# A change to a kernel

A Trainium2 kernel in raw Bass. Each change is traced through the code before it is run; then its result is given, and at the end why.

## The inputs

From the reference program:

~~~python
kernel_name = 'mk_audio_tower_d2_tok_audfeat1024_r4_10583d'
~~~

The reference program's inputs, by name, type and shape:

~~~text
x: float32 [64, 64, 256]
L0_tok_W1: float32 [1024, 256]
L0_tok_b1: float32 [256]
L0_tok_W2: float32 [256, 256]
L0_tok_b2: float32 [256]
L0_attn_w_q: float32 [256, 256]
L0_attn_w_k: float32 [256, 256]
L0_attn_w_v: float32 [256, 256]
L0_attn_w_o: float32 [256, 256]
L0_ffn_w_gate: float32 [256, 8]
L0_ffn_w_expert: float32 [256, 256]
L0_ffn_b_expert: float32 [256]
L1_attn_phazor_real: float32 [256]
L1_attn_phazor_imag: float32 [256]
L1_attn_phazor_init_real: float32 [256]
L1_attn_phazor_init_imag: float32 [256]
L1_attn_last_conv_real: float32 [256]
L1_attn_last_conv_imag: float32 [256]
L1_ffn_Wg: float32 [256, 8]
L1_ffn_W1: float32 [8, 256, 512]
L1_ffn_W2: float32 [8, 256, 512]
L1_ffn_W3: float32 [8, 512, 256]
~~~

## The kernel

This version passes the check below. Parts that the changes do not touch are left out, as marked.

~~~python
from contextlib import ExitStack
import concourse.bass as bass
from concourse import mybir
F32 = mybir.dt.float32
BF16 = mybir.dt.bfloat16
I32 = mybir.dt.int32
ALU = mybir.AluOpType
ACT = mybir.ActivationFunctionType
AX = mybir.AxisListType.X
def audio_tower_kernel(
    nc, x, W1, b1, W2, b2, w_q, w_k, w_v, w_o, w_gate, w_expert, b_expert,
    ph_re, ph_im, pi_re, pi_im, lc_re, lc_im, Wg, M1, M2, M3, out,
):
    P = 128
    B, V, T_IN = x.shape
    DM = W1.shape[1]
    CH = DM // P
    STRIDE = 8
# ... lines 19 to 21 left out
    TS = 4
    STEPS = TILES // TS
    SB = B // STEPS
    SN = TS * P
# ... lines 26 to 52 left out
    with ExitStack() as ctx:
# ... lines 54 to 79 left out
        b1c = sb("b1c", [P, CH])
# ... lines 81 to 111 left out
        VX_W = BT * TS * NH * VW
        W1s = part(M1s, VX_W, STRIDE * DM).rearrange("p (r d) -> p r d", r=STRIDE)
        h1T = part(M1s, VX_W + STRIDE * DM, CH * SN).rearrange("p (c n) -> p c n", c=CH)
# ... lines 115 to 190 left out
        psum = ctx.enter_context(nc.psum_tensor("psum", [P, 8, 512], F32))
        bank = [psum[:, i, :] for i in range(8)]
# ... lines 193 to 221 left out
        p_abs_sum, p_ternaryT, p_layer1, p_layer2, p_batch_in, p_xqT = (
            sem(n) for n in "p_abs_sum p_ternaryT p_layer1 p_layer2 p_batch_in p_xqT".split())
# ... lines 224 to 231 left out
        a_norm3, a_norm4, a_ternaryT, a_pad, a_hidden, a_xqT = (
            sem(n) for n in "a_norm3 a_norm4 a_ternaryT a_pad a_hidden a_xqT".split())
# ... lines 234 to 253 left out
        LAGS = range(6)
# ... lines 255 to 257 left out
        def _(sp):
# ... lines 259 to 266 left out
            for s in range(2):
                sp.dma_start(W1s[64 * s:64 * s + 64], w1_v[s]).then_inc(d_w1, 16)
# ... lines 269 to 313 left out
        def _(pool):
# ... lines 315 to 367 left out
            for slot in range(SLOTS_OF_STEPS):
                iA, iB, iC, iD, iN, iS = (step_of(slot, lag) for lag in LAGS)
                if iA == 0:
# ... lines 371 to 383 left out
                if iN is not None:
                    wait(pool, a_norm3, TS * iN)
# ... lines 386 to 466 left out
        def _(act):
# ... lines 468 to 475 left out
                if i == 0:
                    for r in range(RH):
                        a.activation(xr[:, 0, r], xin_r[:, 0, r], ACT.Copy).then_inc(a_plane, 1)
                    return
                wait(act, p_layer1, CH * (i - 1))
                a.activation(xr[:, i % 2, 0:RH], xin_r[:, i % 2, 0:RH], ACT.Copy).then_inc(a_sorted, 1)
            for n, v in enumerate((ph_re, ph_im, pi_re, pi_im, lc_re, lc_im)):
                act.dma_start(vec[:, n, :], v.rearrange("(c p) -> p c", p=P),
                              allow_slow_non_contiguous=True).then_inc(d_vec, 16)
            act.dma_start(b1c[:], b1.rearrange("(c p) -> p c", p=P), allow_slow_non_contiguous=True).then_inc(d_b, 16)
            act.dma_start(biases[:, 0, :], b2.partition_broadcast(P)).then_inc(d_b, 16)
            act.dma_start(biases[:, 1, :], b_expert.partition_broadcast(P)).then_inc(d_b, 16)
            pad(0)
            sort_x(0)
            act.wait_ge(v_exp, 1)
            a.activation(sv[:, 4, :], sv[:, 5, :], ACT.Exp, scale=-1.0).then_inc(a_decay, 1)
            act.wait_ge(d_b, 48)
            def exps(i, batches):
                for b in batches:
                    act.wait_ge(v_less_max, BT * i + b + 1)
                    a.activation(Eb[:, b % 2], Eb[:, b % 2], ACT.Exp).then_inc(a_exp, 1)
            def gate_exp(i):
                act.wait_ge(v_gate_in, i + 1)
                a.activation(r0[:, 3], r0[:, 2], ACT.Exp).then_inc(a_gate, 1)
            def norm(S, i, rows, ready, signal):
                act.wait_ge(ready, i + 1)
                for t in range(TS):
                    a.activation(rows[:, t, :], H[:, TS * i + t, :], ACT.Identity, bias=S["am"][:, t:t + 1],
                                 scale=S["rstd"][:, t:t + 1]).then_inc(signal, 1)
            def att_columns(i):
                act.wait_ge(p_oqT, i + 1)
                wait(act, p_proj, TS * i)
                a.activation(oqT[:].rearrange("p c n -> p (c n)"), bank[3].bitcast(BF16), ACT.Copy).then_inc(a_oqT, 1)
            def att_quant(i):
                act.wait_ge(v_att_scale, i + 1)
                for t in range(TS):
                    r = a.activation(O[i % 2][:, t, :], O[i % 2][:, t, :], ACT.Copy, bias=MAGIC,
                                     scale=SD["s"][:, t:t + 1])
                r.then_inc(a_att_quant, 1)
            def norm2_rows(i):
                act.wait_ge(v_norm2, i + 1)
                for t in range(TS):
                    a.activation(O[i % 2][:, t, :], H[:, TS * i + t, :], ACT.Identity, bias=SD["am"][:, t:t + 1],
                                 scale=SD["rstd"][:, t:t + 1]).then_inc(a_norm2, 1)
            def norm2_columns(i):
                act.wait_ge(p_norm2T, i + 1)
                a.activation(xT.rearrange("p c n -> p (c n)"), banks(0), ACT.Copy).then_inc(a_norm2T, 1)
            def expert_rows(i, tiles=range(TS)):
                wait(act, v_ffn_added, i)
                for t in tiles:
                    act.wait_ge(p_expert, TS * i + t + 1)
                    a.activation(EO[:, t, :], bank[6 + t % 2][:, 0:DE], ACT.Copy).then_inc(a_expert, 1)
            def keys_masked(i):
                act.wait_ge(v_qk, i + 1)
                kT = ktok[:, 1, :].rearrange("p (t n k) -> p t n k", t=TS, n=DBLK)
                for h in range(2):
                    r = a.activation(KT[:, :, :, 32 * h:32 * (h + 1)], kT, ACT.Copy, scale=head_mask[:, h:h + 1])
                r.then_inc(a_k_masked, 1)
            for slot in range(SLOTS_OF_STEPS):
                iA, iB, iC, iD, iN, iS = (step_of(slot, lag) for lag in LAGS)
                together = iB is not None and iD is not None
# ... lines 537 to 543 stand in the diff
                    if iC is not None and not together:
                        exps(iC, range(0, 2))
                    hidden(0)
                    if iA == 0:
                        hidden(1)
                    if iA + 1 < STEPS:
                        sort_x(iA + 1)
                if iN is not None and not (iN <= 1):
                    gate_exp(iN)
                if together:
                    act.wait_ge(v_norm1_in, together_of(iB))
                    wait(act, p_expert, TS * done(slot - 1, D_LAG))
                    wait(act, v_xq_rows, iB)
                    for t in range(TS):
                        r = a.activation(x1[:, t, :], H[:, TS * iB + t, :], ACT.Identity, bias=nm1[:, t:t + 1],
                                         scale=SB1["rstd"][:, t:t + 1])
                    r.then_inc(a_norm1, 1)
                    att_quant(iD)
                elif iD is not None:
                    att_quant(iD)
                if iN is not None and (iN <= 1):
                    gate_exp(iN)
                if iC is not None and (together or iA is None):
                    exps(iC, range(0, 2))
                if together:
                    act.wait_ge(v_scales, iB + 1)
                    for t in range(TS):
                        r = a.activation(x1[:, t, :], x1[:, t, :], ACT.Copy, bias=MAGIC, scale=SB1["s"][:, t:t + 1])
                    r.then_inc(a_in_quant, 1)
                def embed(i):
                    for k in range(2):
                        act.wait_ge(p_layer2, TS * i + 2 * (k + 1))
                        r = a.activation(H[:, TS * i + 2 * k:TS * i + 2 * k + 2, :].rearrange("p t d -> p (t d)"),
                                         bank[6 + k], ACT.Copy)
                    r.then_inc(a_embed, 1)
                if iA == 0:
                    embed(0)
                    for c in range(CH):
                        act.wait_ge(p_ternaryT, c + 1)
                        a.activation(WT[:, c].rearrange("p w d -> p (w d)"), bank[4 + c].bitcast(BF16), ACT.Copy
                                     ).then_inc(a_ternaryT, 1)
                if iD is not None:
                    att_columns(iD)
                if iB is not None:
                    act.wait_ge(p_xqT, iB + 1)
                    wait(act, p_qkv, TS * iB)
                    a.activation(xqT[:].rearrange("p c n -> p (c n)"), bank[4].bitcast(BF16), ACT.Copy).then_inc(a_xqT, 1)
                if iA is not None and iA > 0:
                    hidden(1)
                if iC is not None and iN is None:
                    exps(iC, range(2, BT))
                if iA is not None and iC is not None:
                    embed(iA)
                if iB is not None:
                    act.wait_ge(v_scales, iB + 1)
                    wait(act, v_qk, iB)
                    wait(act, d_vp, 16 * BT * TS * iB)
                    if iB == 0:
                        act.wait_ge(g_const, 19)
                    for t in range(TS):
                        act.wait_ge(p_qkv, TS * iB + t + 1)
                        qk = bank[(3, 5)[t % 2]]
                        a.activation(qtok[:, t, :], qk[:, 0:DM], ACT.Copy, scale=SB1["sw"][:, 0, t:t + 1])
                        a.activation(ktok[:, 0, DM * t:DM * (t + 1)], qk[:, DM:2 * DM], ACT.Copy,
                                     scale=SB1["sw"][:, 1, t:t + 1])
                        a.activation(vtok[:, t, :, 0:HD],
                                     bank[(2, 4)[t % 2]][:, 0:DM].rearrange("p (h d) -> p h d", d=HD),
                                     ACT.Copy, scale=SB1["sw"][:, 2, t:t + 1]).then_inc(a_qkv, 1)
                if iA is not None and iA > 0 and iC is None:
                    embed(iA)
                if iC is not None and iN is not None:
                    exps(iC, range(2, BT))
                if iN is not None:
                    wait(act, p_norm3T, iN)
                    norm(SE, iN, N3, v_norm3_in, a_norm3)
                    act.wait_ge(p_norm3T, iN + 1)
                    wait(act, v_state_re, iN)
                    wait(act, g_input_im, iN)
                    a.activation(xT3, banks(0), ACT.Copy).then_inc(a_norm3T, 1)
                if iD is not None:
                    wait(act, v_xq_rows, done(slot, B_LAG))
# ... lines 625 to 637 stand in the diff
                wait(act, p_logits, i)
                a.activation(x4T[i].rearrange("p c n -> p (c n)"), banks(0), ACT.Copy).then_inc(a_norm4T, 1)
            def table_rows(n):
                act.wait_ge(v_hot, n + 1)
                a.activation(tables[n][:, :, :, 1, :], in_slot[n], ACT.Copy, scale=row_p[:, 0:1]).then_inc(a_part, 1)
            def gap_exp(n, ts):
                act.wait_ge(v_logit_gap, n)
                a.activation(rs[:, 4, ts], rs[:, 3, ts], ACT.Exp).then_inc(a_pair_gate, 1)
            gate_exp(2)
            act.wait_ge(v_probsT, BT * STEPS)
            norm(SR, 0, X4[0], v_norm4_in, a_norm4)
            act.wait_ge(d_vp, 16 * BT * TS * STEPS)
            norm4_columns(0)
            att_quant(STEPS - 1)
            act.wait_ge(p_values, BT * STEPS)
            norm(SR, 1, X4[1], v_norm4_in, a_norm4)
            att_columns(STEPS - 1)
            norm4_columns(1)
            act.wait_ge(p_scores, BT * STEPS)
            norm(SE, 2, N3_of[2], v_norm3_in, a_norm3)
            norm2_rows(STEPS - 1)
            gap_exp(1, slice(0, EARLY))
            norm2_columns(STEPS - 1)
            act.wait_ge(p_norm3T, 3)
            act.wait_ge(v_state_re, 2)
            act.wait_ge(g_input_im, 2)
            a.activation(xT3, banks(4), ACT.Copy).then_inc(a_norm3T, 1)
            table_rows(0)
            expert_rows(STEPS - 1)
            def last_norm3():
                act.wait_ge(d_xs[0], 16)
                norm(SE, 3, N3_of[3], v_norm3_in, a_norm3)
            def last_norm3_columns():
                act.wait_ge(p_norm3T, STEPS)
                act.wait_ge(v_columns_read, 1)
                for c in range(CH):
                    r = a.activation(xT3[:, SN * c:SN * (c + 1)], bank[(1, 7)[c]], ACT.Copy)
                r.then_inc(a_norm3T, 1)
            def late_norm4(i):
                wait(act, p_logits, i)
                norm(SR, i, X4[i], v_norm4_in, a_norm4)
            def late_norm4_columns(i):
                act.wait_ge(p_norm4T, i + 1)
                act.wait_ge(p_logits, i)
                for c in range(CH):
                    r = a.activation(x4T[i][:, c, :], bank[(1, 7)[c]], ACT.Copy)
                r.then_inc(a_norm4T, 1)
            def slot_rows(j, u):
                act.wait_ge(p_slotT, j + 1)
                a.activation(xrT[:, u].rearrange("p c n -> p (c n)"), bank[0][:, 0:DM], ACT.Copy).then_inc(a_slotT, 1)
            def slot_silu(j, u):
                act.wait_ge(p_up_h, j + 1)
                a.activation(sil[:, u, :], bank[2], ACT.Silu).then_inc(a_silu, 1)
            def slot_act(j, u):
                act.wait_ge(p_actT, j + 1)
                a.activation(actT[:, u].rearrange("p c n -> p (c n)"), bank[4 + u], ACT.Copy).then_inc(a_actT, 1)
            def slot_out(j):
                act.wait_ge(p_down, j + 1)
                if j == 0:
                    act.wait_ge(v_gate_slot, 1)
# ... lines 698 to 738 left out
        def _(dve):
# ... lines 740 to 908 left out
            def minus_max_pair(i, b):
                found = [row_max(i, b), row_max(i, b + 1)]
                less_max(i, b, found[0])
                less_max(i, b + 1, found[1])
# ... lines 913 to 960 left out
            def expert_part(i, tiles):
                return [ln(v.scalar_tensor_tensor(H[:, TS * i + t_, :], EO[:, t_, 0:DM], rg[:, 5, t_:t_ + 1],
                                                  H[:, TS * i + t_, :], ALU.mult, ALU.add)) for t_ in tiles]
# ... lines 964 to 1066 left out
                                               SD["sw"][:, 0, t_:t_ + 1], hrow, ALU.mult, ALU.add)
                    if t_ < TS - 1:
                        added.append(ln(r))
                r.then_inc(v_att_added, 1)
                norm_stats(SD, lambda t_: H[:, TS * i + t_, :], added + [(v_att_added, i + 1)])
                ask_rstd(SD)
            def att_norm2(i):
                answered()
                if i >= NORM2_ACT:
                    minus_mean(SD, v_norm2)
                    return
                for t_ in range(TS):
                    r = v.tensor_scalar(O[i % 2][:, t_, :], H[:, TS * i + t_, :], SD["mv"][:, t_, 0:1],
                                        SD["rstd"][:, t_:t_ + 1], ALU.subtract, ALU.mult)
                r.then_inc(v_norm2, 1)
            def in_stats(i):
                dve.wait_ge(a_embed, i + 1)
                norm_stats(SB1, lambda t_: H[:, TS * i + t_, :])
                ask_rstd(SB1)
            def qk_turned(i):
                dve.wait_ge(a_qkv, TS * (i + 1))
                wait(dve, p_scores, BT * i)
                wait(dve, a_k_masked, i)
                if i == 0:
                    dve.wait_ge(p_ternaryT, CH)
                v.transpose(QT[:].rearrange("p t n k -> p (t n k)"), qtok[:].rearrange("p t d -> p (t d)"))
                v.transpose(ktok[:, 1, :], ktok[:, 0, :]).then_inc(v_qk, 1)
            def att_rows(i):
                dve.wait_ge(p_values, BT * (i + 1))
                wait(dve, p_norm2T, i - 1)
                HB = NH // 4
                rows = [bank[2 + k][:, 0:HB * TS * VW].rearrange("p (h t n) -> p h t n", h=HB, t=TS)
                        for k in range(4)]
                recs = [rec[:, :, HB * k:HB * (k + 1)].rearrange("p t (h a) -> p h t a", a=1) for k in range(4)]
                sums = [ln(v.reciprocal(recs[k], rows[k][:, :, :, HD:VW])) for k in range(4)]
                for k in range(4):
                    own(sums[k])
                    r = v.tensor_tensor(O[i % 2][:, :, HB * HD * k:HB * HD * (k + 1)].rearrange("p t (h d) -> p h t d", d=HD),
                                        rows[k][:, :, :, 0:HD], recs[k].to_broadcast([P, HB, TS, HD]), ALU.mult)
                r.then_inc(v_att_rows, 1)
                dve.wait_ge(v_att_rows, i + 1)
            for slot in range(SLOTS_OF_STEPS):
                iA, iB, iC, iD, iN, iS = (step_of(slot, lag) for lag in LAGS)
                if iD is not None:
                    Oi = O[iD % 2]
                if iB is not None:
                    if iB < 2:
                        in_stats(iB)
                    def batch_var():
                        answered()
                        ln(v.tensor_tensor(SB1["bs"][:, 1, :], SB1["mv"][:, :, 1], SB1["rstd"][:], ALU.mult))
                        own()
                        v.tensor_tensor(SB1["bs"][:, 0, :], SB1["bs"][:, 1, :], SB1["rstd"][:], ALU.mult
                                        ).then_inc(v_batch_in, 1)
                if iN is not None and not (iN <= 1):
                    top_expert(iN)
                together = iB is not None and iD is not None
                if iD is not None:
                    att_center(iD, inputs=together)
                    own()
# ... lines 1127 to 1136 stand in the diff
                if iB is not None:
                    if not together:
                        mean, r_ = SB1["mv"][:, :, 0], SB1["rstd"]
                        for t_ in range(TS):
                            ln(v.tensor_scalar(x1[:, t_, :], H[:, TS * iB + t_, :], mean[:, t_:t_ + 1],
                                               r_[:, t_:t_ + 1], ALU.subtract, ALU.mult))
                    dve.wait_ge(p_batch_in, iB + 1)
                    ask(v.tensor_scalar(SB1["bve"][:], bank[2][:, 0:TS], EPS, None, ALU.add))
                    wait(dve, a_qkv, TS * iB)
                    if together:
                        dve.wait_ge(a_norm1, together_of(iB))
                    own()
                    scales(SB1, x1[:], [(0, HD ** -0.5), (1, 1.0), (2, 1.0)], v_scales)
                    if not together:
                        dve.wait_ge(v_scales, iB + 1)
                        for t_ in range(TS):
                            ln(v.tensor_scalar(x1[:, t_, :], x1[:, t_, :], SB1["s"][:, t_:t_ + 1], MAGIC,
                                               ALU.mult, ALU.add))
                        own()
                if together:
                    att_quant(iD)
                    dve.wait_ge(a_in_quant, together_of(iB))
                if iB is not None:
                    wait(dve, p_xqT, iB)
                    v.tensor_scalar(xq[:], x1[:], MAGIC, 127.0, ALU.subtract, ALU.min).then_inc(v_xq_rows, 1)
                if iN is not None:
                    expert_added(iN, bank[6])
                if iS is not None:
                    if iS == 0:
                        dve.wait_ge(a_k_masked, STEPS)
                        dve.wait_ge(g_decay, 1 + CH)
                    state_re(iS)
                if iC is not None:
                    turn(iC, 0)
                    turn(iC, 1)
                    minus_max_pair(iC, 2)
                if iA is not None and iA + 1 < STEPS:
                    sort_x(iA + 1)
                if iB == 0:
                    ssm_tables()
                if iN is not None:
                    answered()
                    minus_mean(SE, v_norm3_in)
                if iD is not None:
                    att_added(iD)
                if iS is not None:
                    state_im(iS)
                if iC is not None:
                    turn(iC, 2)
                    turn(iC, 3)
                if iD is not None:
                    att_norm2(iD)
                values_first = iA is not None and iC is not None
                if values_first:
                    att_rows(iC)
                    att_stats(iC)
                    in_stats(iB + 1)
                if iB is not None:
                    qk_turned(iB)
                if iC == STEPS - 1:
                    state_turn(0)
                    state_re(1)
                if iC is not None and not values_first:
                    att_rows(iC)
                    att_stats(iC)
# ... lines 1202 to 1358 left out
            def slots_hot(which, tiles, n, s):
                v.tensor_tensor(in_slot[which], kt(s[:, :, 0:tiles], n),
                                slot_no[:, 0:n].rearrange("p (k t s) -> p k t s", k=1, t=1).to_broadcast([P, 2, tiles, n]),
                                ALU.is_equal).then_inc(v_hot, 1)
            def table_tiles(which, tiles, n):
                dve.wait_ge(v_hot, which + 1)
                v.tensor_tensor(tables[which][:, :, :, 0, :], in_slot[which], kt(tile_no[:, :, 0:tiles], n), ALU.mult
# ... lines 1366 to 1427 left out
            def gate_tables(which, tiles, n):
                if which > 0:
                    dve.wait_ge(d_xs[(1, STEPS - 1)[which - 1]], 16)
                for m in range(3):
                    r = v.tensor_tensor(gate_table[which][:, :, :, m, :], in_slot[which],
                                        kt(gate_part[:, m, :, 0:tiles], n), ALU.mult)
# ... lines 1434 to 1497 left out
                    more_blocks(bank[7][:, TS * E:(TS + 1) * E])
                    v.engine_nop().then_inc(v_ranked, 1)
                    more_positions(FIRST)
                    pair_slots(FIRST)
                if j == 5:
                    slots_hot(1, FIRST, MORE, slot_in)
                    table_tiles(1, FIRST, MORE)
                    rows_of(EARLY, TS)
                    rows_hot(2)
                    full_experts(1, FULL_EARLY, MORE)
                    more_used()
                if j == 6:
                    dve.wait_ge(p_table, 2)
                    token_of(bank[7], FULL_EARLY, MORE)
                    state_re(3)
                if j == 7:
                    state_im(3)
                    gates_of(2, slice(EARLY, FIRST))
                if j == 8:
                    state_turn(3)
                    gate_tables(1, FIRST, MORE)
                if j == 9:
                    slot_gates(1, FULL_EARLY, MORE, bank[4])
                    ssm_added(3, SR, [bank[1], bank[7]])
                if j == 10:
                    answered()
                    minus_mean(SR, v_norm4_in)
                if j == 11:
                    dve.wait_ge(p_logits, STEPS)
                    top_two(FIRST, TS, bank[7])
                if j == 12:
                    dve.wait_ge(p_places2, 3)
                    own(ranks(FIRST, TS, bank[1]))
                    rest_blocks(bank[1][:, TS * E:(TS + 1) * E])
                    positions(TILES, ALU.is_le, R_lim, R_at)
                if j == 13:
                    move_last(TILES)
                    pair_slots(TILES)
                    wrap_slots()
                    slots_hot(2, TILES, REST, far_slot)
                    table_tiles(2, TILES, REST)
                if j == 14:
                    rows_of(FIRST, TS)
                    rows_hot(3)
                    rest_experts()
                    dve.wait_ge(p_table, 3)
                    token_of(bank[1], FULL, REST)
                    rest_targets(bank[1], FULL, REST)
                if j == 15:
                    gates_of(3, slice(FIRST, TILES))
                    gate_tables(2, TILES, REST)
                if j == 16:
                    slot_gates(2, FULL, REST, bank[7])
            with dve.Fori(0, REST // 2) as t_:
                slot_gate(2 * t_ + FULL, 1)
                slot_gate(2 * t_ + FULL + 1, 0)
        @block.tensor
        def _(pe):
            mm = nc.tensor.matmul
            tr = nc.tensor.transpose
            def keep_busy(n, z):
# ... lines 1559 to 1564 stand in the diff
                    wait(pe, v_sorted, i)
                    wait(pe, a_embed, i)
                order = list(range(RH, STRIDE)) + list(range(RH))
                for n, r in list(enumerate(order))[lo:hi]:
                    if i == 0 and c == 0:
                        if r < RH:
                            pe.wait_ge(a_plane, r + 1)
                        else:
# ... lines 1573 to 1589 stand in the diff
                    mm(z, ones_b[:], bias3[:, 0, :], start=False, stop=True).then_inc(p_layer2, 1)
            def scores(i, slot, batches):
                pe.wait_ge(a_k_masked, i + 1)
                wait(pe, a_norm2T, done(slot - 1, D_LAG))
                wait(pe, a_norm3T, done(slot - 1, N_LAG))
                for b in batches:
                    wait(pe, v_less_max, BT * i + b - 1)
                    for n in range(DBLK):
                        for t in range(TS):
                            last = mm(bank[b % 2][32 * t:32 * t + 32, 64 * n:64 * n + 64],
                                      QT[32 * b:32 * b + 32, t, n, :], KT[32 * b:32 * b + 32, t, n, :],
                                      start=True, stop=True)
                    last.then_inc(p_scores, 1)
            def values(i, slot, batches):
                pe.wait_ge(d_vp, 16 * BT * TS * (i + 1))
                if slot < STEPS:
                    pe.wait_ge(a_xqT, slot)
                    pe.wait_ge(v_xq_rows, slot)
                    wait(pe, a_oqT, done(slot, D_LAG))
                else:
                    wait(pe, a_qkv, TS * done(slot, B_LAG))
                pe.wait_ge(v_probsT, BT * i + batches[-1] + 1)
                for h in range(NH):
                    w = TS * VW
                    for b in batches:
                        last = mm(bank[2 + h // 4][32 * b:32 * b + 32, w * (h % 4):w * (h % 4 + 1)],
                                  PT[:, b % 2, h, :], Vx[:, b, :, h, :], start=True, stop=True)
                last.then_inc(p_values, len(batches))
            def state_rows(i, z):
                pe.wait_ge(v_ssm_out, i + 1)
                for t in range(TS):
                    for c in range(CH):
                        last = tr(z[t // 2][:, DM * (t % 2) + P * c:DM * (t % 2) + P * (c + 1)],
                                  uR[i % 2][:, SN * c + P * t:SN * c + P * (t + 1)], ident[:])
                last.then_inc(p_ssm_rows, 1)
            def norm3_columns(i, z):
                for t in range(TS):
                    pe.wait_ge(a_norm3, TS * i + t + 1)
                    for c in range(CH):
                        last = tr(z[c][:, P * t:P * (t + 1)], N3_of[i][:, t, P * c:P * (c + 1)], ident[:])
                last.then_inc(p_norm3T, 1)
            def norm4_columns(i, z):
                for t in range(TS):
                    pe.wait_ge(a_norm4, TS * i + t + 1)
                    for c in range(CH):
                        last = tr(z[c][:, P * t:P * (t + 1)], X4[i][:, t, P * c:P * (c + 1)], ident[:])
                last.then_inc(p_norm4T, 1)
            def logits(i, z):
                pe.wait_ge(a_norm4T, i + 1)
                for t in range(TS):
                    for c in range(CH):
                        last = mm(z[:, E * t:E * (t + 1)], x4T[i][:, c, P * t:P * (t + 1)],
                                  Wgs[:, c, :], start=(c == 0), stop=(c == CH - 1))
                last.then_inc(p_logits, 1)
            def places0(i, to):
                pe.wait_ge(v_mask, i + 1)
                mk = mask_b[:]
                z = to[:, 0:TS * E].rearrange("p (t e) -> p t e", e=E)
                here = TS * i
                mm(z, tri_b[:], mk[:, here:here + TS, :], start=True, stop=False)
                for n in range(here):
                    mm(z, ones_b[:], mk[:, n:n + 1, :].to_broadcast([P, TS, E]), start=False, stop=False)
                for t in range(TS - 1):
                    last = mm(z[:, t + 1:TS, :], ones_b[:], mk[:, here + t:here + t + 1, :].to_broadcast([P, TS - 1 - t, E]),
                              start=False, stop=(t == TS - 2))
                last.then_inc(p_places, 1)
            def att_mean(i):
                pe.wait_ge(v_batch_att, i + 1)
                mm(bank[3][:, 0:2 * TS], batch_mean[:], SD["bs"][:].rearrange("p a t -> p (a t)"),
                   start=True, stop=True).then_inc(p_batch_att, 1)
            def att_columns(i):
                pe.wait_ge(v_oq_rows, i + 1)
                for c in range(CH):
                    for t in range(TS):
                        last = tr(bank[3].bitcast(BF16)[:, SN * c + P * t:SN * c + P * (t + 1)],
                                  oq[:, t, P * c:P * (c + 1)], ident_b[:])
                last.then_inc(p_oqT, 1)
            def att_proj(i):
                pe.wait_ge(a_oqT, i + 1)
                for t in range(TS):
                    for c in range(CH):
                        last = mm(bank[6 + t // 2][:, DM * (t % 2):DM * (t % 2 + 1)], oqT[:, c, P * t:P * (t + 1)],
                                  WT[:, c, 3, :], start=(c == 0), stop=(c == CH - 1))
                    last.then_inc(p_proj, 1)
# ... lines 1674 to 1681 left out
            def expert_rows(i, tiles=range(TS)):
                pe.wait_ge(a_norm2T, i + 1)
                pe.wait_ge(v_att_added, i + 1)
                for t in tiles:
                    wait(pe, a_expert, TS * i + t - 1)
                    z = bank[6 + t % 2]
                    mm(z[:, 0:DE], xT[:, 0, P * t:P * (t + 1)], WE[:, 0, :], start=True, stop=False)
                    mm(z[:, 0:DM], ones_b[:], bias3[:, 1, :], start=False, stop=False)
                    mm(z[:, 0:DE], xT[:, 1, P * t:P * (t + 1)], WE[:, 1, :], start=False, stop=True
                       ).then_inc(p_expert, 1)
            def batch_mean_in(i, slot):
                pe.wait_ge(v_batch_in, i + 1)
                wait(pe, v_att_rows, done(slot - 1, C_LAG))
                mm(bank[2][:, 0:TS], batch_mean[:], SB1["bs"][:, 0, :], start=True, stop=True).then_inc(p_batch_in, 1)
# ... lines 1696 to 1701 left out
                        last = tr(bank[4].bitcast(BF16)[:, SN * c + P * t:SN * c + P * (t + 1)],
                                  xq[:, t, P * c:P * (c + 1)], ident_b[:])
                last.then_inc(p_xqT, 1)
            def qkv(i, slot):
                pe.wait_ge(a_xqT, i + 1)
                if slot < STEPS:
                    wait(pe, v_att_rows, done(slot, C_LAG))
                else:
                    wait(pe, a_oqT, done(slot, D_LAG))
                pe.wait_ge(v_xq_rows, i + 1)
                for t in range(TS):
                    wait(pe, a_qkv, TS * i + t - 1)
                    for c in range(CH):
                        mm(bank[(3, 5)[t % 2]], xqT[:, c, P * t:P * (t + 1)],
                           WT[:, c, 0:2, :].rearrange("p w d -> p (w d)"), start=(c == 0), stop=(c == CH - 1))
                    for c in range(CH):
                        last = mm(bank[(2, 4)[t % 2]][:, 0:DM], xqT[:, c, P * t:P * (t + 1)],
                                  WT[:, c, 2, :], start=(c == 0), stop=(c == CH - 1))
                    last.then_inc(p_qkv, 1)
            layer1(0, 0)
            pe.wait_ge(g_const, 19)
            pe.wait_ge(v_abs_sum, 1)
            mm(bank[2][:, 0:4], ones[:], wsum[:], start=True, stop=True).then_inc(p_abs_sum, 1)
            layer1(0, 1)
            layer2(0)
            pe.wait_ge(v_ternary, 1)
            for c in range(CH):
                for w in range(4):
                    for o in range(CH):
                        last = tr(bank[4 + c].bitcast(BF16)[:, DM * w + P * o:DM * w + P * (o + 1)],
                                  wter[:, w, o, P * c:P * (c + 1)], ident_b[:])
                last.then_inc(p_ternaryT, 1)
            layer1(1, 0, 0, 4)
            batch_mean_in(0, 1)
            layer1(1, 0, 4)
            layer1(1, 1, 0, 3)
            in_columns(0)
            layer1(1, 1, 3)
            qkv(0, 1)
            layer2(1)
            layer1(2, 0, 0, 3)
            scores(0, 2, range(0, 2))
            layer1(2, 0, 3, 6)
            batch_mean_in(1, 2)
            layer1(2, 0, 6)
            scores(0, 2, range(2, BT))
            layer1(2, 1, 0, 2)
            in_columns(1)
            layer1(2, 1, 2)
            values(0, 2, range(0, 2))
            layer2(2)
            values(0, 2, range(2, BT))
            qkv(1, 2)
            layer1(3, 0, 0, 5)
            pe.wait_ge(v_att_rows, 1)
            pe.wait_ge(a_qkv, TS * 2)
            att_mean(0)
            layer1(3, 0, 5)
            scores(1, 3, range(0, 2))
            layer1(3, 1, 0, 2)
# ... lines 1762 to 1778 stand in the diff
            pe.wait_ge(a_qkv, TS * 3)
# ... lines 1780 to 1794 stand in the diff
                if iC is not None:
                    scores(iC, slot, range(2, BT))
                if iD is not None:
                    att_columns(iD)
                if iB is not None:
                    in_columns(iB)
                if iD is not None:
                    wait(pe, a_expert, TS * done(slot - 1, D_LAG))
                    wait(pe, v_kept, done(slot, N_LAG))
                    att_proj(iD)
                if iB is not None:
                    qkv(iB, slot)
                if iC is not None:
                    values(iC, slot, range(0, 2))
                if iN is not None:
                    wait(pe, v_less_max, BT * done(slot, C_LAG))
                    wait(pe, a_norm2T, done(slot - 1, D_LAG))
                    norm3_columns(iN, bank[0:2])
                if iC is not None:
                    values(iC, slot, range(2, BT))
                if iD is not None:
                    wait(pe, v_less_max, BT * done(slot, C_LAG))
                    wait(pe, a_norm3T, done(slot, N_LAG))
                    norm2_columns(iD)
                    expert_rows(iD, range(0, 1))
                    if iC == 2:
                        pe.wait_ge(a_expert, TS * iD)
                        keep_busy(6, bank[7])
                        pe.wait_ge(v_att_rows, 3)
                        att_mean(2)
                    expert_rows(iD, range(1, TS))
            def places2(n, lo, hi, counted, z):
                pe.wait_ge(v_mask2, n + 1)
                w = hi - lo + counted
                zt = z[:, 0:w * E].rearrange("p (t e) -> p t e", e=E)
                mm(zt, tri_b[:], mask2[:, lo:lo + w, :], start=True, stop=False)
                for t in range(lo + w - 1):
                    here = max(t + 1, lo)
                    last = mm(zt[:, here - lo:w, :], ones_b[:], mask2[:, t:t + 1, :].to_broadcast([P, lo + w - here, E]),
                              start=False, stop=(t == lo + w - 2))
                last.then_inc(p_places2, 1)
            def slot_tables(n, tiles, width, z):
                pe.wait_ge(a_part, n + 1)
                pe.wait_ge(v_tile, n + 1)
                for t in range(tiles):
                    pe.wait_ge(v_row, t // TS + 1)
                    for k in range(2):
                        last = mm(z[:, 0:2 * width], in_row[t // TS][:, k, t % TS, :],
                                  tables[n][:, k, t].rearrange("p w a -> p (w a)"),
                                  start=(t == 0 and k == 0), stop=(t == tiles - 1 and k == 1))
                last.then_inc(p_table, 1)
            def gate_columns(n, tiles, width, z):
                pe.wait_ge(v_gate_table, n + 1)
                for t in range(tiles):
                    for k in range(2):
                        last = mm(z[:, 0:3 * width], in_row[t // TS][:, k, t % TS, :],
                                  gate_table[n][:, k, t].rearrange("p w a -> p (w a)"),
                                  start=(t == 0 and k == 0), stop=(t == tiles - 1 and k == 1))
                last.then_inc(p_gate_table, 1)
            last = STEPS - 1
            pe.wait_ge(v_att_rows, STEPS)
# ... lines 1856 to 1858 left out
            keep_busy(10, bank[2])
            pe.wait_ge(v_ssm_added, 1)
            keep_busy(10, bank[2])
# ... lines 1862 to 1867 left out
            keep_busy(4, bank[2])
            logits(0, bank[2])
            keep_busy(12, bank[7])
            att_columns(last)
            norm4_columns(1, bank[0:2])
            pe.wait_ge(v_kept, 3)
            att_proj(last)
            logits(1, bank[2][:, E * TS:])
            pe.wait_ge(v_ssm_added, 2)
            keep_busy(8, bank[4])
# ... lines 1878 to 1881 left out
            keep_busy(4, bank[6])
            expert_rows(last, range(0, 1))
            keep_busy(4, bank[7])
            slot_tables(0, EARLY, FULL_EARLY, bank[3])
            expert_rows(last, range(1, TS))
# ... lines 1887 to 1901 left out
            def slot_up(j, u):
                e = pe.value_load(exi[0:1, bass.ds(j, 1)], min_val=0, max_val=E - 1)
                pe.wait_ge(a_slotT, j + 1)
                for w, z, signal in ((M1s, bank[2], p_up_h), (M2s, bank[3], p_up_g)):
                    for c in range(CH):
                        last = mm(z, xrT[:, u, c, :], w[:, bass.ds(e, 1), c, :].rearrange("p a h -> p (a h)"),
# ... lines 1908 to 1916 left out
            def slot_down(j, u):
# ... lines 1918 to 1921 left out
                for c in range(HC):
                    last = mm(bank[6][:, 0:DM], actT[:, u, c, :],
# ... lines 1924 to 1980 left out
            keep_busy(6, bank[2])
# ... lines 1982 to 2015 left out
~~~

## The check

Each version is built for the chip and then run in the instruction-level simulator with its race detector on. The run must end, and the outputs must be finite and agree with the reference within bounds. A version can fail by a data race, a semaphore race, a deadlock, NaN or inf, wrong values, a read of memory that it has not written, or a refusal by the build. The simulator fills memory that was never written with NaN and refuses most reads of bytes that still belong to an earlier tile.

## Change 1, to the kernel above

~~~diff
--- before.py
+++ after.py
@@ -537,7 +537,8 @@
                 def hidden(c):
                     act.wait_ge(p_layer1, CH * iA + c + 1)
                     wait(act, p_layer2, TS * iA)
-                    a.activation(h1T[:, c, :], bank[6 + c], ACT.Relu, bias=b1c[:, c:c + 1]).then_inc(a_hidden, 1)
+                    z = bank[5] if iA == STEPS - 1 and c == 1 else bank[6 + c]
+                    a.activation(h1T[:, c, :], z, ACT.Relu, bias=b1c[:, c:c + 1]).then_inc(a_hidden, 1)
                 if iA is not None:
                     if iA + 1 < STEPS:
                         pad(iA + 1)
@@ -625,13 +626,13 @@
                     if iD >= NORM2_ACT:
                         norm2_rows(iD)
                     norm2_columns(iD)
-                if iB == 3:
+                if iB is not None and iB >= 2:
                     keys_masked(iB)
                 if iD is not None:
                     if iD == 0:
                         act.wait_ge(d_zero, 16)
                     expert_rows(iD)
-                if iB is not None and not (iB == 3):
+                if iB is not None and iB < 2:
                     keys_masked(iB)
             def norm4_columns(i):
                 act.wait_ge(p_norm4T, i + 1)
@@ -1127,10 +1128,12 @@
                     scales(SD, Oi[:], [(3, 1.0)], v_att_scale)
                 elif iB is not None:
                     batch_var()
+                if iC is not None and iN == 0:
+                    minus_max_pair(iC, 0)
                 if iN is not None and (iN <= 1):
                     dve.wait_ge(g_const, 24)
                     top_expert(iN)
-                if iC is not None:
+                if iC is not None and not (iN == 0):
                     minus_max_pair(iC, 0)
                 if iD is not None and not together:
                     att_quant(iD)
@@ -1559,6 +1562,7 @@
                 for _ in range(n):
                     mm(z, ident_b[:], bias3[:].rearrange("p a d -> p (a d)"), start=True, stop=True)
             def layer1(i, c, lo=0, hi=STRIDE):
+                z = bank[5] if i == STEPS - 1 and c == 1 else bank[6 + c]
                 if c == 0 and lo == 0:
                     if i == 0:
                         pe.wait_ge(d_w1, 32)
@@ -1573,17 +1577,17 @@
                             pe.wait_ge(v_plane, r - RH + 1)
                     elif r == 0 and c == 0:
                         pe.wait_ge(a_sorted, i)
-                    last = mm(bank[6 + c], W1s[:, r, P * c:P * (c + 1)],
+                    last = mm(z, W1s[:, r, P * c:P * (c + 1)],
                               xr[:, i % 2, r].rearrange("p b l -> p (b l)"),
                               start=(n == 0), stop=(n == STRIDE - 1))
                 if hi == STRIDE:
                     last.then_inc(p_layer1, 1)
-            def layer2(i):
+            def layer2(i, tiles=range(TS)):
                 pe.wait_ge(a_hidden, CH * (i + 1))
                 if i == 0:
                     pe.wait_ge(d_w2, 16)
                     pe.wait_ge(v_biases, 1)
-                for t in range(TS):
+                for t in tiles:
                     z = bank[6 + t // 2][:, DM * (t % 2):DM * (t % 2 + 1)]
                     for c in range(CH):
                         mm(z, h1T[:, c, P * t:P * (t + 1)], W2s[:, c, :], start=(c == 0), stop=False)
@@ -1762,17 +1766,18 @@
             batch_mean_in(2, 3)
             layer1(3, 1, 2, 5)
             scores(1, 3, range(2, BT))
+            att_columns(0)
             layer1(3, 1, 5, 7)
-            att_columns(0)
+            pe.wait_ge(a_hidden, CH * STEPS - 1)
+            att_proj(0)
             layer1(3, 1, 7)
             in_columns(2)
             pe.wait_ge(a_hidden, CH * STEPS)
-            att_proj(0)
             values(1, 3, range(0, 2))
             pe.wait_ge(v_att_added, 1)
-            layer2(3)
+            layer2(3, range(0, 1))
             values(1, 3, range(2, BT))
-            keep_busy(5, bank[0])
+            layer2(3, range(1, TS))
             qkv(2, 3)
             wait(pe, v_less_max, BT * done(3, C_LAG))
             norm2_columns(0)
@@ -1780,15 +1785,18 @@
             att_mean(1)
             pe.wait_ge(d_we, 48)
             pe.wait_ge(a_embed, STEPS)
-            expert_rows(0)
+            expert_rows(0, range(0, 2))
+            scores(2, STEPS, range(0, 2))
+            expert_rows(0, range(2, TS))
             for slot in range(STEPS, SLOTS_OF_STEPS):
                 iA, iB, iC, iD, iN, iS = (step_of(slot, lag) for lag in LAGS)
                 if iN is not None and not (iN <= 1):
                     places0(iN, bank[6])
                 if iB is not None:
                     batch_mean_in(iB, slot)
-                    keep_busy(6, bank[0])
-                if iC is not None:
+                    if slot > STEPS:
+                        keep_busy(6, bank[0])
+                if iC is not None and slot > STEPS:
                     scores(iC, slot, range(0, 2))
                 if iN is not None and (iN <= 1):
                     places0(iN, bank[6])
~~~

### Trace

1. Hunks in order.
 - ACT `hidden`: step 3, c = 1 reads bank 5 instead of bank 7.
 - ACT: `keys_masked(2)` moves ahead of `expert_rows(0)`.
 - DVE: in the slot with iN == 0, `minus_max_pair(iC, 0)` moves ahead of `top_expert(0)`.
 - PE `layer1`: `z` becomes bank 5 for (3, 1). `layer2` gains `tiles`.
 - PE slot 3: `att_columns(0)` moves before `layer1(3, 1, 5, 7)`; `att_proj(0)` moves before `layer1(3, 1, 7)` behind a wait for a_hidden 7; `layer2(3)` is split 1 + 3 around the second half of `values(1)`; `keep_busy(5, bank[0])` goes.
 - PE: `expert_rows(0)` is split 2 + 2 around `scores(2, STEPS, range(0, 2))`, and slot 4 skips its keep_busy and that scores call.

2. Constants. TS = 4, CH = 2, STRIDE = 8, and the calls fit STEPS = 4 and BT = 4. The fixed calls (`scores(1, 3)`, `att_mean(0)` in slot 3, `places0` from slot 4) give lags 0 to 4 for A, B, C, D, N. Slot 3 has iA 3, iB 2, iC 1, iD 0, no iN. Slot 4 has iB 3, iC 2, iD 1, iN 0.

3. Is bank 5 free when `layer1(3, 1, 0, 2)` first writes it? The latest earlier writers are `qkv(1)` (t = 1, 3) and `values(0)`. Their readers are the ACT copies and DVE `att_rows(0)`. PE has already passed `pe.wait_ge(v_att_rows, 1)` and `pe.wait_ge(a_qkv, TS * 2)` = 8, both before `att_mean(0)`. Those two waits close it.

4. Does anything write bank 5 while the eight-matmul group is open? Between r pieces come `scores` (banks 0, 1), `batch_mean_in` (bank 2), `att_columns` (bank 3) and `att_proj` (banks 6, 7). `in_columns(2)` writes bank 4. By the Trainium skill's PSUM page a start matmul clears has_written bits only in its own bank and written quadrants, so the bank 5 sum survives. `values(1, 3)` does write bank 5, but after `pe.wait_ge(a_hidden, CH * STEPS)` = 8, which is hidden(1)'s read. The PE and ACT selections of `z` use the same condition, `STEPS - 1` and c == 1.

5. Is `att_proj(0)` safe in banks 6 and 7? Bank 6 held layer1(3, 0), read by ACT hidden(0). a_hidden is 6 after step 2 and 7 after hidden(0) of step 3; the wait is `CH * STEPS - 1` = 7. Bank 7 last held layer2(2), read by embed(2), and `layer1(3, 0)` began with `wait(pe, a_embed, i)` = 3. The step 3 c = 1 product no longer sits in bank 7. No overlap.

6. Can the earlier `att_proj(0)` form a cycle? It needs a_oqT 1. ACT in slot 3 does hidden(0) (p_layer1 7, issued), the norm1 rows, `att_quant(0)`, `exps(1, 0..1)`, the in_quant rows, then `att_columns(0)`. hidden(1), which needs p_layer1 8, comes later in ACT order. exps needs v_less_max 6, from scores(1, 0..1), issued. v_scales needs p_batch_in 3, from `batch_mean_in(2, 3)`, issued. DVE runs scales, then `att_quant(0)`, the apparent source of v_oq_rows, then the xq rows. None of the printed waits asks for the last piece of layer1(3, 1) or for `in_columns(2)`. ACT next waits p_xqT 3; PE issues `layer1(3, 1, 7)` and `in_columns(2)` after att_proj, so hidden(1) follows. No cycle.

7. Does `att_columns(0)` in bank 3 collide? It was already after `scores(1, 3, range(2, BT))`; only two layer1 pieces now follow rather than precede it. Bank 3's old contents, qkv(1) and att_mean(0), are read before a_qkv 8 and before the DVE chain that yields v_oq_rows. Closed by `pe.wait_ge(v_oq_rows, i + 1)`.

8. Split layer2(3). Tile 0 goes to bank 6 after `pe.wait_ge(v_att_added, 1)`, the DVE reader of banks 6 and 7. Tiles 1 to 3 follow `values(1, 3, range(2, BT))`. Tile 1's start clears bits on bank 6, yet tile 0's group is finished, so its data stays. ACT embed(3) waits p_layer2 14, then 16: reading bank 6 begins after tile 1, while tiles 2 and 3 write bank 7. Each tile still increments once, total 16.

9. Deadlock through that split? `values(1, 3, range(2, BT))` needs v_probsT 8. DVE reaches turn(1, 3) after `att_added(0)` (p_proj is up), and the turns need exps(1, 2..3), which ACT issues before `embed(3)`: in slot 3 iN is None, so exps precedes embed. DVE waits for embed only in `in_stats(iB + 1)`, after `att_rows(1)`, which needs p_values 8. PE then issues layer2 tiles 1 to 3, so a_embed reaches 4. `qkv(2, 3)` needs v_att_rows 2, which DVE gives before in_stats. The chain runs forward.

10. `keys_masked(2)` earlier on ACT: it needs v_qk 3, from `qk_turned(2)`. That needs a_qkv 12, p_scores 8 and a_k_masked 2, all independent of expert rows. ACT precedes it with `norm2_columns(0)`, needing p_norm2T 1 from PE after qkv. KT's old readers, scores(1), are covered by `wait(dve, p_scores, BT * i)` = 8 behind v_qk. PE `expert_rows(0, range(0, 2))` waits a_expert −1 and 0, nothing, so PE reaches scores without ACT evacuating a row.

11. Early `scores(2, 4, 0..1)`: waits are a_k_masked 3, a_norm2T 1 (ACT has read banks 0 and 1), a_norm3T 0, v_less_max 7 then 8. DVE finished all of step 1's pairs before qk_turned(2). QT is written before v_qk 3. Expert tile 2 then waits a_expert 1, tile 3 waits 2; ACT supplies them after keys_masked(2). Could a later PE write spoil banks 0 and 1? `keep_busy(6, bank[0])` is guarded by `slot > STEPS`; batch_mean_in uses bank 2 and places0 uses bank 6. The next scores, b = 2, waits v_less_max 9. p_scores still rises by one per batch, and slot 4 skips the duplicate.

12. DVE reorder in slot 4: pair(2, 0) needs p_scores 10, issued before the loop. It precedes `top_expert(0)`, and ACT runs gate_exp(0) before exps(2, 0..1). Does the pair need those exps? Batches 0 and 1 reuse Eb slots freed by step 1's turns, so no printed line makes it so. PE places0(0) waits v_mask 1 with no later PE work needed by DVE first: batch_mean_in(3) is ahead of it. The bodies of `row_max`, `less_max` and `top_expert` are left out; shared scratch there cannot be settled. In other slots, iN != 0, the order is as before.

13. `places0(0, bank[6])` once stood behind scores(2, 0..1). Does it now meet ACT reading expert tile 2 in bank 6? Expert tile 3 only forces a_expert 2. `batch_mean_in(3, 4)` waits v_batch_in 4, and `v_mask` comes from routing step 0, whose logits appear to be the columns beyond DM in EO. The removed call's waits (a_k_masked 3, a_norm2T 1, v_less_max 8) never covered a_expert either, apart from a_k_masked 3, which used to be signalled after `expert_rows(0)` on ACT. That ordering is lost, so v_mask must carry it. The router's reading of all four tiles of EO does so, though its printed wait is left out.

14. Slot 4 `att_proj(1)` still has `wait(pe, a_expert, TS * done(slot - 1, D_LAG))` = 4, and removing keep_busy removes no wait. h1T and W1s share memory with M1s; the load's waits are left out, while p_layer1 and p_layer2 keep their final counts.

15. Weighing: the riskiest access is layer1(3, 1) in bank 5, closed by v_att_rows 1 and a_qkv 8 before it and a_hidden 8 after it. The remaining doubt is step 13's bank 6 order and unseen DVE scratch or weight-load waits. No fault is met in the printed lines, so the forecast is a pass.

Verdict before the run: it passes the check (chance of passing: 85 in 100).

### Result

The version passed the check.

## Why change 1 passed

A near version failed with a data race:

~~~text
PsumBankConflict: PSUM bank conflict (core 0): PE WRITE(psum) and the earlier Activation READ(psum) both use PSUM bank 5, partitions 0-31, and nothing orders them: the earlier instruction is Activation instruction #86 and engine PE is only synchronized with Activation instructions through #85.
Prior Instruction I-798 : ACT Activation wait:S[p_layer2]>=12 out=[dt.float32@M1s_set+6912:[[8192, 128], [1, 512]]] in=[dt.float32@psum_set+2560:[[4096, 128], [1, 512]], dt.float32@b1c_set+1:[[2, 128], [1, 1]], 1, 0] func=ActivationFunctionType.Relu  update:S[a_hidden]++1
[cut]
~~~

From that version to this one:

~~~diff
--- before.py
+++ after.py
@@ -1773,4 +1773,5 @@
             layer1(3, 1, 7)
             in_columns(2)
+            pe.wait_ge(a_hidden, CH * STEPS)
             values(1, 3, range(0, 2))
             pe.wait_ge(v_att_added, 1)
@@ -1794,5 +1795,6 @@
                 if iB is not None:
                     batch_mean_in(iB, slot)
-                    keep_busy(6, bank[0])
+                    if slot > STEPS:
+                        keep_busy(6, bank[0])
                 if iC is not None and slot > STEPS:
                     scores(iC, slot, range(0, 2))
~~~

The easiest place to break is bank 5. `layer1(3, 1)` now accumulates there and ACT `hidden(1)` reads it. The next PE writer is `values(1, 3, range(0, 2))`: `bank[2 + h // 4]` reaches bank 5 for the last quarter of the heads, and b = 0 covers partitions 0-31. The line that orders them is `pe.wait_ge(a_hidden, CH * STEPS)`, which waits for 8, the increment of that read.

The near version lacks this line. It also runs `keep_busy(6, bank[0])` in slot 4, which the message does not concern. Its message names a PE write against an Activation read at `psum_set+2560`, which is 5 × 512, with bias `b1c_set+1`, a wait for p_layer2 12 and an update of a_hidden. That is `hidden(1)` of step 3. The PE writer is not named; it is likely the b = 0 matmuls of `values`. Its own `pe.wait_ge(a_xqT, slot)` asks for 3, the copy just before `hidden(1)` on ACT, likely the #85 of the message. The earlier wait for `CH * STEPS - 1` covers only `hidden(0)`.

The deciding rule comes from the message: accesses by two engines to one bank and partition group need an order. The Trainium skill's PSUM page gives the same rule by bank and quadrant. On entry, bank 5 is freed by `pe.wait_ge(v_att_rows, 1)` and `pe.wait_ge(a_qkv, TS * 2)`. Behaviour on a chip is not run.

The trace in hindsight. The forecast was right. Step 4 decided it, with step 3 for the entry to bank 5; the near run bears out only the wait for a_hidden 8 of step 4, not the entry waits of step 3.

Step 7 is loose in "only two layer1 pieces now follow rather than precede it", which holds only if a piece is one matmul: one call, `layer1(3, 1, 5, 7)`, changed sides, holding two matmuls; `layer1(3, 1, 7)` followed `att_columns(0)` before as well.

Step 12 left the bodies of `row_max`, `less_max` and `top_expert` open. Step 13 rested on a guess that v_mask follows the reading of all EO tiles. Step 14 left the weight-load waits open. The pass settles these for the simulator only: no race or wrong value was reported.

To carry over. When an accumulation moves to another PSUM bank, find the next writer of the new bank and check that its wait covers the read, since a wait for the increment before it leaves that read uncovered.
